# A change to a kernel

A Trainium2 kernel in raw Bass. Each change is traced through the code before it is run; then its result is given, and at the end why.

## The inputs

From the reference program:

~~~python
kernel_name = 'mk_adaln_ffn_d2_seqx_r4_a31d63'
~~~

The reference program's inputs, by name, type and shape:

~~~text
x: float32 [32, 64, 1024]
itok_B_0_15: int32 [32]
L0_cond_weights: float32 [16, 64, 64]
L0_ffn_w12: float32 [2048, 1024]
L0_ffn_b12: float32 [2048]
L0_ffn_w3: float32 [1024, 1024]
L0_ffn_b3: float32 [1024]
L1_cond_W: float32 [1024, 1024]
L1_cond_lora_A: float32 [16, 1024, 16]
L1_cond_lora_B: float32 [16, 16, 1024]
L1_ffn_W_org: float32 [1024, 1024]
L1_ffn_lora_down: float32 [8, 1024, 64]
L1_ffn_lora_up: float32 [8, 64, 1024]
L1_ffn_lora_keys: float32 [8, 128]
L1_ffn_Wq: float32 [128, 1024]
~~~

## The kernel

This version passes the check below. Parts that the changes do not touch are left out, as marked.

~~~python
from contextlib import ExitStack
import concourse.bass as bass
from concourse import mybir
from concourse.alu_op_type import AluOpType as ALU
F32 = mybir.dt.float32
F32R = mybir.dt.float32r
I32 = mybir.dt.int32
ACT = mybir.ActivationFunctionType
AX_X = mybir.AxisListType.X
P = 128
B, S, D = 32, 64, 1024
K = D // P
HALVES = 2
TOK = B * S // HALVES
TN = 512
TILES = TOK // TN
BT = TN // S
BH = TOK // S
PAIRS = BH // 2
RANK = 16
E, ER = 8, 64
KE = E * ER // P
NCOND = 16
WARM = 5
KEY = 128
SCORE_SCALE = 1.0 / (S * KEY ** 0.5)
IN_X = (0, 2, 3, 4)
TO_BLOCK = (0, 0, 2, 3, 1, 3, 2)
ENDS = (1, 4, 6, 5)
E_BANK = (6, 4, 6, 4, 6, 0, 2)
E_ADDS = ((), ((0, 0),), ((2, 2),), ((3, 2),), ((1, 3),), ((3, 3), (2, 2)), ((2, 2),))
E_ENDS = ((1, 0), (4, 0), (6, 0), (5, 0))
KINDS = ("up0", "up1", "down", "lin", "exp", "expup")
STAGES = [(h, kind) for h in range(HALVES) for kind in KINDS]
NSTAGE = len(STAGES)
PRODUCTS = [(s, i) for s in range(NSTAGE) for i in range(7)]
LAST = len(PRODUCTS) - 1
FIRST = [PRODUCTS.index((s, 0)) for s in range(NSTAGE)]
UPS = ("up0", "up1")
def kind_of(n):
    return STAGES[PRODUCTS[n][0]][1]
def groups_in(n):
    return 6 if kind_of(n) == "exp" else 4
def chunks_in(n):
    return 2 if kind_of(n) == "expup" else 4
def stage_of(h, kind):
    return h * len(KINDS) + KINDS.index(kind)
def phase_of(h, kind, i):
    return FIRST[stage_of(h, kind)] + i
def lora_in_product(n):
    return kind_of(n) == "lin" and PRODUCTS[n][1] in ENDS
def lora_count(n):
    s, i = PRODUCTS[n]
    return 4 * STAGES[s][0] + sorted(ENDS).index(i) + 1
def groups_of(j):
    return range(2 * j, 2 * j + 2)
LORA = 3
S_PLACE, S_AFTER = {}, {}
T_ID, T_LAST, T_WHEN = {}, [], {}
# ... lines 60 to 69 left out
    _users.update((_half, _n) for _half in _halves)
# ... lines 71 to 76 left out
def t_halves(n, when):
    return [half for half in T_ID if T_WHEN[half] == (n, when)]
def s_split_beside(n):
    if kind_of(n) == "exp" and PRODUCTS[n][1] == 6:
        return [n + 1, n + 2]
    if n == LAST or kind_of(n + 1) == "up0" and PRODUCTS[n][1] == 6 or kind_of(n) == "expup" and PRODUCTS[n][1] == 0:
        return []
    return [n + 1]
def t_half_of(n, g):
    return 0 if kind_of(n) == "expup" else g // 2
# ... lines 87 to 107 left out
def act_first(n):
    i = PRODUCTS[n][1]
    if kind_of(n) in UPS and i in (0, 2, 3) or kind_of(n) == "lin" and i in IN_X:
        return [("snap", n, 0)] + ([("silu", n - 1, g) for g in groups_of(1)] if kind_of(n) in UPS and i == 2 else [])
    return []
def act_snaps(n):
    i = PRODUCTS[n][1]
    if kind_of(n) in UPS and i in (0, 2, 3) or kind_of(n) == "lin" and i in IN_X:
        return [("snap", n, 1)]
    return [("esnap", n, 0), ("esnap", n, 2)] if kind_of(n) == "exp" and i == 0 else []
def act_silus(n):
    i = PRODUCTS[n][1]
    if kind_of(n) in UPS and i == 1:
        return [("silu", n, g) for g in groups_of(0)]
    return [("silu", n, g) for g in range(4)] if kind_of(n) in UPS and i == 6 else []
def dve_half(n, j):
    i, kind = PRODUCTS[n][1], kind_of(n)
    if kind in UPS:
        if i in (1, 5, 6):
            return [("add", n, j)]
        return [("gate", n, g) for g in groups_of(j)] if i == 4 else []
    if kind == "down":
        return [("add", n, j)] if i in (0, 2, 3) else [("addb", n, g) for g in groups_of(j)]
    if kind == "lin":
        return [("add", n, j)] if i in (1, 5, 6) else []
    return [("add", n, j)]
def dve_after(n):
    i, kind = PRODUCTS[n][1], kind_of(n)
    if kind == "exp":
        return [("eadd", n, k) for k in range(len(E_ADDS[i]))] + ([("scale", n, 2)] if i == 6 else [])
    return [] if kind == "expup" and i == 6 else dve_half(n, 1)
def dve_post(n):
    i, kind = PRODUCTS[n][1], kind_of(n)
    if kind in UPS and i == 6:
        return [("gate", n, g) for g in range(4)]
    return [("scale", n, 3)] if kind == "exp" and i == 5 else []
def dve_own(n):
    kind, i = kind_of(n), PRODUCTS[n][1]
    if n == LAST:
        return [[("add one", n, g) for g in groups_of(j)] for j in range(2)]
    if kind == "exp" or kind == "expup" and i == 6:
        return [dve_half(n, 0), dve_half(n, 1)]
    return [dve_half(n, 0), []]
MIX_LATE = (6, 7)
MIX_BETWEEN = {(2, 3): (0, 1), (3, 3): (2, 3), (5, 3): (4, 5), (6, 2): (6, 7)}
def mix_bank(h, c):
    return ((0, 2, 4, 6, 4, 6, 4, 6) if h == 0 else (4, 6, 4, 6, 0, 2, 0, 2))[c]
def by_quarters(h, c):
    return h > 0 or c in MIX_LATE
def dve_scales(n):
    return [("scale", n, 0), ("scale", n, 1)] if kind_of(n) == "exp" and PRODUCTS[n][1] == 5 else []
GROUP_AT, SNAP_AT, SUM_AT, TMADE_AT, LOAD_AT = {}, {}, {}, {}, {}
# ... lines 160 to 167 left out
        SUM_AT[_what] = len(SUM_AT) + 1
    for _what in t_sums_beside(_n):
        TMADE_AT[_what] = len(TMADE_AT) + 1
W_LOADS = {"exp": (("11", 0), ("22", 3), ("12", 1), ("21", 2), ("21 again", 0)), "expup": (("lower", 3), ("upper", 1))}
E_LOADS = (("11", 0), ("12", 1), ("21", 2), ("22", 3), ("21 again", 0))
# ... lines 173 to 177 left out
W_BUFFER = {"11": 0, "12": 1, "21": 2, "22": 3, "21 again": 0, "lower": 3, "upper": 1}
def e_load_at(h, block):
    return 16 * ((2 * h + (2 if block == "21 again" else 1)) if E_LOADS_BUFFER[block] == 0 else h + 1)
E_LOADS_BUFFER = dict(E_LOADS)
def group_end(n):
    return GROUP_AT[n, groups_in(n) - 1]
def t_at(n, j):
    return T_ID[n, j] + 1
S_ORDER = {"S1": 1, "S2": 2, "S4": 3, "S3": 4}
def s_at(s, name):
    return 4 * s + S_ORDER[name]
def build(nc, x_pairs, x_t, idx, cond_t, b_upgate, b_down, lora_a, lora_b, keys_t, wq_t,
# ... lines 190 to 192 left out
    with ExitStack() as ctx:
        def sb(name, shape, dt=F32):
            return ctx.enter_context(nc.sbuf_tensor(name, shape, dt))
        def sem(name):
            return ctx.enter_context(nc.semaphore(name))
        r = sb("r", [P, 10, 4 * TN])
        s_hi, s_lo = sb("s_hi", [P, 2, 4 * TN], F32R), sb("s_lo", [P, 2, 4 * TN], F32R)
        t_hi, t_lo = sb("t_hi", [P, 4, 8 * P], F32R), sb("t_lo", [P, 4, 8 * P], F32R)
# ... lines 201 to 218 left out
        banks = ctx.enter_context(nc.psum_tensor("banks", [P, 8, TN], F32))
# ... lines 220 to 228 left out
        a_raw = r[:, 8, :].rearrange("p (t n) -> p t n", t=TILES)
        up_w11, up_w21, up_w12, up_w22 = (w[:, b, j * 8 * P:(j + 1) * 8 * P] for b in (3, 1) for j in range(2))
        up_t1, up_t2 = we[:, 2, :], we[:, 3, :]
        t2_sb = we[:, 2:4, :].rearrange("p b n -> p (b n)")
        ones = r[:, 5, 0:3 * P]
        idx_loaded = sem("idx_loaded")
        cond_loaded = sem("cond_loaded")
        small_loaded = sem("small_loaded")
        wq_loaded = sem("wq_loaded")
        ones_made, mix_zeroed = sem("ones_made"), sem("mix_zeroed")
        consts_made, masks_made = sem("consts_made"), sem("masks_made")
        mix_made = [sem("mix_made0"), sem("mix_made1"), sem("mix_made2")]
        x_loaded = [sem(f"x_loaded{c}") for c in range(PAIRS)]
        mixed_full = sem("mixed_full")
        mixed_copied = sem("mixed_copied")
        w_loaded = [sem(f"w_loaded{b}") for b in range(4)]
        we_loaded = [sem(f"we_loaded{b}") for b in range(4)]
        t_made = sem("t_made")
        t_hi_done, t_ready = sem("t_hi_done"), sem("t_ready")
        s_made = sem("s_made")
        s_hi_done, s_ready = sem("s_hi_done"), sem("s_ready")
        first_hi_done, first_ready = sem("first_hi_done"), sem("first_ready")
        group_done = sem("group_done")
        snapped, summed = sem("snapped"), sem("summed")
        xres_loaded = [sem(f"xres_loaded{b}") for b in range(4)]
        a_gathered = [sem(f"a_gathered{t}") for t in range(TILES)]
        b_gathered = sem("b_gathered")
        a_laid = sem("a_laid")
        b_diffed = sem("b_diffed")
        lora_hi_done, lora_ready = sem("lora_hi_done"), sem("lora_ready")
        xr_full, xr_ready = sem("xr_full"), sem("xr_ready")
        lora_crossed = sem("lora_crossed")
        y_summed = sem("y_summed")
        y_cleared = sem("y_cleared")
        parts_full, parts_copied = sem("parts_full"), sem("parts_copied")
        spread_made = sem("spread_made")
        q_full, q_copied = sem("q_full"), sem("q_copied")
        scores_full = sem("scores_full")
        max_done, bias_done, exp_done = sem("max_done"), sem("bias_done"), sem("exp_done")
        inv_done, rows_done = sem("inv_done"), sem("rows_done")
        coef_full, coef_ready = sem("coef_full"), sem("coef_ready")
        stored, stored_last = [sem(f"stored{b}") for b in range(4)], sem("stored_last")
        def first_block(h, own):
            return (0 if h == 0 else 4) if own else (4 if h == 0 else 0)
        def act_blocks(s):
            h, kind = STAGES[s]
            if kind == "expup":
                return [e_block(b) for b in range(4)]
            base = first_block(h, kind in ("up0", "up1", "lin"))
            return [r[:, base + b, :] for b in range(4)]
        def out_blocks(s):
            h, kind = STAGES[s]
            p, q = first_block(h, True), first_block(h, False)
            if kind in UPS:
                sub = int(kind[2])
                return [r[:, q + sub, :], None, r[:, q + 2 + sub, :], r[:, 8, :]]
            if kind == "lin":
                return [r[:, q + b, :] for b in range(4)]
            return [r[:, p + b, :] for b in range(4)]
        def x_pair(c):
            place = st[:, c // 2, :] if c < 4 else r[:, 6 + c // 2, :]
            return place[:, c % 2 * D:(c % 2 + 1) * D]
        def e_block(b):
            return r[:, 8 + b // 2, (b % 2) * 2 * TN:(b % 2 + 1) * 2 * TN]
        def bank_of(n, g):
            s, i = PRODUCTS[n]
            if g >= 4:
                return E_BANK[i] + g - 4
            return g if i in IN_X else 4 + g
        def half_banks(n, j):
            return banks[:, bank_of(n, 2 * j):bank_of(n, 2 * j) + 2, :].rearrange("p b m -> p (b m)")
        def to_block(n):
            return TO_BLOCK[PRODUCTS[n][1]]
        def half_block(n, j):
            return out_blocks(PRODUCTS[n][0])[to_block(n)][:, j * 2 * TN:(j + 1) * 2 * TN]
        def group_block(n, g, b=None):
            return out_blocks(PRODUCTS[n][0])[to_block(n) if b is None else b][:, g * TN:(g + 1) * TN]
        def w_half(b, j):
            return w[:, b, j * 8 * P:(j + 1) * 8 * P]
        def t_source(n, j):
            s, i = PRODUCTS[n]
            kind = STAGES[s][1]
            if kind == "expup":
                return (up_w11, up_w21, up_t2, up_t1, up_w22, up_w12, up_w21)[i]
            if j == 2:
                return we[:, (0, 2, 2, 0, 3, 1, 0)[i], :]
            if kind == "exp":
                return w_half((0, 2, 2, 0, 3, 1, 0)[i], j)
            return t2_sb[:, j * 8 * P:(j + 1) * 8 * P] if i == 2 else w_half((0, 2, 0, 0, 3, 1, 2)[i], j)
        def s_sums(s):
            return (we[:, 0, :], we[:, 1, :]) if STAGES[s][1] == "expup" else (st[:, 0, :], st[:, 1, :])
        def lora_source(n):
            i = PRODUCTS[n][1]
            t, col = (1 if i >= 5 else 0), (0 if i in (1, 6) else 4 * P)
            return lora_b_sb[:, t, col:col + 4 * P], xr[:, t, :]
        def lora_place(parts, n):
            slot = T_ID[n, LORA] % 4
            return parts[:, slot, 0:4 * P], parts[:, slot, 4 * P:6 * P]
        def s_place(n):
            slot, half = S_PLACE[n]
            return slot, slice(half * 2 * TN, (half * 2 + chunks_in(n)) * TN)
        def s_source(n):
            s, i = PRODUCTS[n]
            a = act_blocks(s)
            lower, upper = s_sums(s)
            return (a[0], a[1], upper, lower, upper, lower, a[3])[i]
# ... lines 335 to 349 left out
        def wait_taken(eng, n, g):
            i, j = PRODUCTS[n][1], g // 2
            if g >= 4:
                if i == 0:
                    eng.wait_ge(snapped, SNAP_AT["esnap", n, 2])
                else:
                    eng.wait_ge(summed, SUM_AT["eadd", n, len(E_ADDS[i]) - 1])
                return
            if ("snap", n, j) in SNAP_AT:
                eng.wait_ge(snapped, SNAP_AT["snap", n, j])
            for what in (("add", n, j), ("addb", n, g)):
                if what in SUM_AT:
                    eng.wait_ge(summed, SUM_AT[what])
            if i == 4 and ("gate", n, g) in SUM_AT:
                eng.wait_ge(summed, SUM_AT["gate", n, g])
        def make_mixing(eng, copy, half, blocks):
            with eng.Fori(0, PAIRS // 2) as i:
                for parity, j in blocks:
                    rows = slice(j * S, (j + 1) * S)
                    v = eng.value_load(idx_sb[0:1, bass.ds(i * 4 + (half * BH + parity * 2 + j), 1)],
                                       min_val=0, max_val=NCOND - 1)
                    eng.wait_ge(cond_loaded, 16)
                    copy(mix[rows, bass.ds(i * 2 + parity, 1), rows].rearrange("p a m -> p (a m)"),
                         cond_sb[0:S, bass.ds(v, 1), :].rearrange("p a m -> p (a m)")).then_inc(
                        mix_made[j * (1 + parity)], 1)
        def sync_engine(sp):
            sp.dma_start(cond_sb[0:S, :, :], cond_t).then_inc(cond_loaded, 16)
            def load_w(s, block):
                h, kind = STAGES[s]
                b = W_BUFFER[block]
                if block == "21 again":
                    sp.wait_ge(t_ready, t_at(phase_of(h, "exp", 3), 1))
                elif kind == "expup":
                    sp.wait_ge(t_ready, t_at(phase_of(h, "exp", 4 if block == "lower" else 5), 1))
                    if block == "lower":
                        sp.wait_ge(t_made, TMADE_AT[s - 1, "T3", 1])
                elif s > 0 and STAGES[s - 1][1] == "expup":
                    e = phase_of(h - 1, "exp", 0)
                    if block == "11":
                        sp.wait_ge(t_ready, t_at(e + 6, 1))
                    elif block == "21":
                        sp.wait_ge(t_made, TMADE_AT[s - 2, "T4", 1])
                        sp.wait_ge(t_ready, t_at(e + 2, 1))
                    else:
                        sp.wait_ge(t_ready, t_at(FIRST[s - 1] + (6 if block == "22" else 5), 0))
                elif s > 0:
                    sp.wait_ge(t_ready, t_at(FIRST[s - 1] + {"11": 3, "22": 4, "12": 5, "21": 6}[block], 1))
                    if block == "22":
                        sp.wait_ge(t_made, TMADE_AT[s - 1, "T3", 1])
                sp.dma_start(w[:, b, :], w_dram[kind][row_of[block]]).then_inc(w_loaded[b], 16)
            def load_we(h, block):
                b = E_LOADS_BUFFER[block]
                lin, e = stage_of(h, "lin"), phase_of(h, "exp", 0)
                if block == "21 again":
                    sp.wait_ge(t_ready, t_at(e + 3, 2))
                elif b >= 2:
                    sp.wait_ge(t_ready, t_at(FIRST[lin] + 2, 1))
                    sp.wait_ge(t_made, TMADE_AT[lin, "T4", 1])
                elif h > 0:
                    sp.wait_ge(t_ready, t_at(phase_of(h - 1, "exp", 6), 2))
                    sp.wait_ge(s_ready, phase_of(h - 1, "expup", 5) + 1)
                sp.dma_start(we[:, b, :], w_expin[row_of[block]]).then_inc(we_loaded[b], 16)
            def load_x(h, c):
                if h > 0:
                    last = ("exp", 5) if c < 2 else ("exp", 4) if c < 4 else ("expup", 5 if c < 6 else 6)
                    sp.wait_ge(s_ready, phase_of(h - 1, *last) + 1)
                sp.dma_start(x_pair(c), x_pairs[h * PAIRS + c]).then_inc(x_loaded[c], 16)
            def load_xres(h, b):
                up = stage_of(h, "up1")
                if b == 3:
                    sp.wait_ge(s_ready, FIRST[up] + 6 + 1)
                else:
                    sp.wait_ge(s_made, s_at(up, "S4" if b == 1 else "S3"))
                m, t = b % 2, b // 2
                src = x_t[m * 4:(m + 1) * 4, :, h * TOK + t * TN:h * TOK + (t + 1) * TN]
                sp.dma_start(r[:, first_block(h, True) + b, :].rearrange("p (k n) -> p k n", n=TN),
                             src.rearrange("k p n -> p k n")).then_inc(xres_loaded[b], 16)
            def gather_a(h):
                sp.wait_ge(summed, SUM_AT["gate", phase_of(h, "up1", 6), 3])
                for t in range(TILES):
                    with sp.Fori(0, BT) as b:
                        v = sp.value_load(idx_sb[0:1, bass.ds(b + (h * BH + t * BT), 1)], min_val=0, max_val=NCOND - 1)
                        sp.dma_start(a_raw[:, t, bass.ds(b * P, P)], lora_a[v]).then_inc(a_gathered[t], 16)
            def gather_b(h):
                sp.wait_ge(a_laid, (h + 1) * TILES)
                for b in range(BH):
                    v = sp.value_load(idx_sb[0:1, h * BH + b:h * BH + b + 1], min_val=0, max_val=NCOND - 1)
                    rows = slice(b % BT * RANK, (b % BT + 1) * RANK)
                    sp.dma_start(lora_b_sb[rows, b // BT, :], lora_b[v]).then_inc(b_gathered, 16)
            for c in range(1, 4):
                load_x(0, c)
            load_w(0, "11")
            for c in range(4, PAIRS):
                load_x(0, c)
            for block in ("21", "12", "22"):
                load_w(0, block)
            sp.wait_ge(idx_loaded, 16)
            for s in range(NSTAGE):
                h, kind = STAGES[s]
                if kind in ("up0", "up1", "down", "lin"):
                    if kind == "down":
                        gather_a(h)
                    if kind == "lin":
                        load_we(h, "11")
                        load_we(h, "12")
                    load_w(s + 1, "11")
                    if kind == "up1":
                        load_xres(h, 1)
# ... lines 458 to 470 left out
                    if kind == "up0" and h == 0:
                        sp.wait_ge(mix_made[0], 2 * PAIRS)
                        for parity in range(2):
                            sp.wait_ge(mix_made[1 + parity], 2 * (PAIRS // 2))
                        sp.dma_start(wq_sb, wq_t).then_inc(wq_loaded, 16)
                elif kind == "exp":
                    load_w(s, "21 again")
                    load_we(h, "21 again")
                    load_w(s + 1, "lower")
                    load_w(s + 1, "upper")
                    if h + 1 < HALVES:
                        for c in (2, 3, 0, 1):
                            load_x(h + 1, c)
                        load_w(s + 2, "21")
                        load_w(s + 2, "11")
                elif h + 1 < HALVES:
                    for c in range(4, PAIRS):
                        load_x(h + 1, c)
                    load_w(s + 1, "12")
                    load_w(s + 1, "22")
            for g in range(4):
                sp.wait_ge(summed, SUM_AT["add one", LAST, g])
                sp.dma_start(out_t[g, :, TOK + TN:TOK + 2 * TN], group_block(LAST, g)).then_inc(stored_last, 16)
            for b in range(4):
                sp.wait_ge(stored[b], (2 if b == 2 else 4) * 16)
            sp.wait_ge(stored_last, 4 * 16)
        def pool_engine(pool):
            pool.wait_ge(idx_loaded, 16)
            make_mixing(pool, pool.tensor_copy, 0, [(0, 0), (1, 0)])
            for dst, src in ((b_up_sb, b_upgate), (b_dn_sb, b_down), (keys_sb, keys_t)):
                pool.dma_start(dst[:, :], src).then_inc(small_loaded, 16)
            pool.memset(mask[:, :], 1.0).then_inc(consts_made, 1)
            pool.memset(same[:, :], 0.0).then_inc(consts_made, 1)
            pool.memset(y_sum[:, :, :], 0.0).then_inc(y_cleared, 1)
            pool.wait_ge(consts_made, 2)
            pool.affine_select(out=mask[:, :], in_=mask[:, :], compare_op=ALU.is_ge, fill=0.0, base=0,
                               pattern=[[-RANK, BT]], channel_multiplier=1).then_inc(consts_made, 1)
            pool.wait_ge(consts_made, 3)
            pool.affine_select(out=mask[:, :], in_=mask[:, :], compare_op=ALU.is_ge, fill=0.0, base=RANK - 1,
                               pattern=[[RANK, BT]], channel_multiplier=-1).then_inc(consts_made, 1)
            for c in range(4):
                pool.wait_ge(consts_made, 4 + c)
                pool.affine_select(out=same[:, :], in_=same[:, :], compare_op=ALU.not_equal, fill=1.0, base=-32 * c,
                                   pattern=[[0, 3], [-1, BH]], channel_multiplier=1).then_inc(consts_made, 1)
            pool.wait_ge(mixed_full, PAIRS)
            make_mixing(pool, pool.tensor_copy, 1, [(0, 0), (1, 0)])
            pool.wait_ge(mix_made[0], 2 * PAIRS)
            make_mixing(pool, pool.tensor_copy, 1, [(0, 1), (1, 1)])
            for parity in range(2):
                pool.wait_ge(mix_made[1 + parity], 2 * (PAIRS // 2))
            def store(h, u, j):
                b, n = TO_BLOCK[u], phase_of(h, "expup", u)
                pool.wait_ge(summed, SUM_AT["add", n, j])
                m, t = b % 2, b // 2
                k = m * 4 + 2 * j
                dst = out_t[k:k + 2, :, h * TOK + t * TN:h * TOK + (t + 1) * TN].rearrange("k p n -> p k n")
                src = r[:, first_block(h, True) + b, j * 2 * TN:(j + 1) * 2 * TN].rearrange("p (k n) -> p k n", n=TN)
                pool.dma_start(dst, src).then_inc(stored[b], 16)
            for h in range(HALVES):
                pool.wait_ge(b_gathered, (h + 1) * BH * 16)
                pool.tensor_tensor(lora_b_sb[:, 1, 0:4 * P], lora_b_sb[:, 1, 0:4 * P], lora_b_sb[:, 1, 4 * P:],
                                   ALU.subtract).then_inc(b_diffed, 1)
                pool.wait_ge(group_done, group_end(phase_of(h, "lin", 6)))
                pool.memset(spread, 0.0).then_inc(spread_made, 1)
                pool.wait_ge(spread_made, 3 * h + 1)
                pool.memset(xr[0:BH, 1, P:P + S], 1.0).then_inc(spread_made, 1)
                pool.memset(xr[2 * BH:3 * BH, 1, P + S:2 * P], 1.0).then_inc(spread_made, 1)
                for u in (1, 4, 5, 6) if h == 0 else (1, 4, 5):
                    store(h, u, 0)
                    store(h, u, 1)
        def tensor_engine(pe):
            def product(n, g, p, start, stop):
                out = banks[:, bank_of(n, g), :]
                at, slot = ((g * 2 if kind_of(n) == "expup" else g % 2 * 4) + p) * P, T_ID[n, t_half_of(n, g)] % 4
                w_hi, w_lo = t_hi[:, slot, at:at + P], t_lo[:, slot, at:at + P]
                slot, cols = s_place(n)
                cols = slice(cols.start + p * TN, cols.start + (p + 1) * TN)
                x_hi, x_lo = s_hi[:, slot, cols], s_lo[:, slot, cols]
                pe.matmul(out, w_hi, x_hi, start=start, stop=False, skip_group_check=True)
                pe.matmul(out, w_hi, x_lo, start=False, stop=False, skip_group_check=True)
                return pe.matmul(out, w_lo, x_hi, start=False, stop=stop, skip_group_check=True)
            def wait_bank_free(n, g):
                s, i = PRODUCTS[n]
                h, kind = STAGES[s]
                if kind == "expup" and i == 0:
                    wait_taken(pe, phase_of(h, "exp", 5 if g < 2 else 6), 4 + g % 2)
                elif g >= 4:
                    if i == 0:
                        wait_taken(pe, phase_of(h, "lin", 6), g - 2)
                    elif i == 1:
                        wait_taken(pe, n, g - 4)
                    elif i == 2:
                        wait_taken(pe, n - 1, g - 2)
                    elif i < 5:
                        wait_taken(pe, n - 2, g)
                        if i == 4 and g == 5:
                            pe.wait_ge(exp_done, h + 1)
                    elif i == 5:
                        wait_taken(pe, n - 1, g - 4)
                    else:
                        wait_taken(pe, n - 2, g - 2)
                        if g == 5:
                            pe.wait_ge(coef_ready, h + 1)
                elif kind == "up0" and i < 2 and h == 0:
                    pe.wait_ge(mixed_copied, (1, 7)[i] + g // 2)
                elif kind == "up0" and i == 0:
                    pe.wait_ge(mixed_copied, h * PAIRS + 7 + g // 2)
                elif kind == "up0" and i == 1:
                    wait_taken(pe, phase_of(h - 1, "expup", 6), g)
                elif i == 0:
                    wait_taken(pe, FIRST[s - 1] + 4, g)
                elif i == 1:
                    if kind == "exp" and g >= 2:
                        wait_taken(pe, n - 1, g + 2)
                    else:
                        wait_taken(pe, FIRST[s - 1] + 6, g)
                    if kind == "lin" and g in (0, 3):
                        pe.wait_ge(xr_ready, h * TILES + (1 if g == 0 else 2))
                elif i == 5 and kind == "exp":
                    wait_taken(pe, *((n - 2, g + 4) if g < 2 else (n - 1, g + 2)))
                else:
                    wait_taken(pe, n - {2: 2, 3: 1, 4: 1, 5: 4, 6: 1}[i], g)
                    if kind == "expup" and i == 5 and h + 1 < HALVES:
                        pe.wait_ge(mixed_copied, (h + 1) * PAIRS + 3 + g // 2)
            def lora_out(n):
                s, i = PRODUCTS[n]
# ... lines 597 to 625 left out
            def wait_mixing(h, c):
                pe.wait_ge(mix_made[0], h * PAIRS + c + 1)
                pe.wait_ge(mix_made[1 + c % 2], h * (PAIRS // 2) + c // 2 + 1)
                pe.wait_ge(x_loaded[c], (h + 1) * 16)
            def mixing():
                for c in range(PAIRS - len(MIX_LATE)):
                    bank = mix_bank(0, c)
                    wait_mixing(0, c)
                    if c >= 4:
                        pe.wait_ge(mixed_copied, c - 1)
                    out = banks[:, bank:bank + 2, :].rearrange("p a (k m) -> p (a k) m", m=P)
                    for k in range(K):
                        last = pe.matmul(out[:, k, :], x_pair(c)[:, k * P:(k + 1) * P], mix[:, c, :], start=True, stop=True)
                    last.then_inc(mixed_full, 1)
            def mixing_between(h, pairs):
                for c in pairs:
# ... lines 642 to 647 left out
                    for k in range(K):
                        for q in range(2):
                            for j in range(2):
                                rows, cols = slice(j * S, (j + 1) * S), slice(q * S, (q + 1) * S)
                                last = pe.matmul(banks[cols, bank + j, k * S:(k + 1) * S],
                                                 x_pair(c)[rows, k * P + q * S:k * P + (q + 1) * S],
                                                 mix[rows, c, rows], start=True, stop=True, skip_group_check=True)
                    last.then_inc(mixed_full, 1)
            def route(n, g):
                s, i = PRODUCTS[n]
                h = STAGES[s][0]
                if (i, g) == (3, 5):
# ... lines 660 to 662 left out
                    for k in range(K):
                        rows = slice(32 * (k % 4), 32 * (k % 4 + 1))
                        last = pe.matmul(router[rows, 0:KEY], y_sum[:, k, :], wq_sb[:, k * KEY:(k + 1) * KEY],
                                         start=(k < 4), stop=(k >= 4), skip_group_check=True)
                    last.then_inc(parts_full, 1)
                if (i, g) == (4, 0):
                    pe.wait_ge(parts_copied, h + 1)
                    pe.wait_ge(consts_made, 8)
                    pe.matmul(router[:, P:P + 3 * BH], q_parts, same[:, :], start=True, stop=True).then_inc(q_full, 1)
                if (i, g) == (4, 1):
                    pe.wait_ge(q_copied, h + 1)
                    pe.wait_ge(small_loaded, 48)
                    pe.matmul(router[0:3 * BH, 2 * P:2 * P + E], q_sb[:, :], keys_sb[:, :],
                              start=True, stop=True).then_inc(scores_full, 1)
                if (i, g) == (5, 1):
                    wait_taken(pe, n - 1, 3)
                    pe.wait_ge(rows_done, 2 * (h + 1))
                    pe.wait_ge(spread_made, 3 * (h + 1))
                    pe.matmul(coef_bank[:, 0:KE * BH], spread, coef_rows.rearrange("q k b -> q (k b)"),
                              start=True, stop=True).then_inc(coef_full, 1)
            pe.wait_ge(ones_made, 1)
            for _ in range(WARM):
                pe.matmul(banks[:, 7, 0:2 * P], ones[:, 0:P], ones[:, P:3 * P], start=True, stop=True)
            pe.wait_ge(mix_zeroed, 2)
            for n in range(LAST + 1):
                s, i = PRODUCTS[n]
                h, kind = STAGES[s]
                if n == 0:
                    mixing()
                if kind == "lin" and i < 2:
                    lora_in(h, i, (4, 7)[i])
                lora = lora_in_product(n)
                for g in range(groups_in(n)):
                    if n == 0:
                        pe.wait_ge(first_ready, 1)
                    else:
                        pe.wait_ge(s_ready, n + 1)
                    pe.wait_ge(t_ready, t_at(n, t_half_of(n, g)))
                    wait_bank_free(n, g)
                    fresh = g >= 4 or i in (0, 1, 5)
                    begun = lora and g >= 2
                    for p in range(chunks_in(n)):
                        if n == 0 and p == 2:
                            pe.wait_ge(s_ready, 1)
                        last = product(n, g, p, fresh and p == 0 and not begun, p == chunks_in(n) - 1)
                    if lora and g == 1:
                        pe.wait_ge(lora_ready, lora_count(n))
                        pe.wait_ge(t_ready, t_at(n, LORA))
                        wait_bank_free(n, 2)
                        wait_bank_free(n, 3)
                        lora_out(n)
                    elif not lora or g >= 2:
                        last.then_inc(group_done, 1)
                    if kind == "exp":
                        route(n, g)
                    if n == 0 and g == 1:
                        mixing_between(0, MIX_LATE)
                    if kind == "expup" and h + 1 < HALVES and (i, g) in MIX_BETWEEN:
                        mixing_between(h + 1, MIX_BETWEEN[i, g])
        def scalar_engine(act):
            act.dma_start(idx_sb[:, :], idx).then_inc(idx_loaded, 16)
            act.dma_start(x_pair(0), x_pairs[0]).then_inc(x_loaded[0], 16)
            def s_split(n):
                s, i = PRODUCTS[n]
                if S_AFTER[n] >= 0:
                    act.wait_ge(group_done, group_end(S_AFTER[n]))
                if i in (0, 1, 6):
                    wait_block(act, s, {0: 0, 1: 1, 6: 3}[i])
                else:
                    act.wait_ge(s_made, s_at(s, {2: "S2", 3: "S1", 4: "S4", 5: "S3"}[i]))
                slot, cols = s_place(n)
                act.copy(s_hi[:, slot, cols], s_source(n)).then_inc(s_hi_done, 1)
            def t_split(beside, when, which=(0, 1, 2, LORA)):
                for n, j in t_halves(beside, when):
# ... lines 737 to 740 left out
                    if T_ID[n, j] >= 4:
                        act.wait_ge(group_done, GROUP_AT[T_LAST[T_ID[n, j] - 4]])
                    if j == LORA:
                        act.wait_ge(b_gathered, (h + 1) * BH * 16)
                        if i == 6:
                            act.wait_ge(b_diffed, h + 1)
                        act.wait_ge(xr_ready, h * TILES + (2 if i >= 5 else 1))
                        (b, x), (b_hi, x_hi) = lora_source(n), lora_place(t_hi, n)
                        act.copy(b_hi, b).then_inc(lora_hi_done, 1)
                        act.copy(x_hi, x).then_inc(t_hi_done, 1)
                        continue
                    if i not in (0, 1, 4):
                        act.wait_ge(t_made, TMADE_AT[s, {2: "T2", 3: "T1", 5: "T3", 6: "T4"}[i], j])
                    elif kind == "expup":
                        block = "upper" if i == 4 else "lower"
                        act.wait_ge(w_loaded[W_BUFFER[block]], LOAD_AT[s, block])
                    else:
                        block = {0: "11", 1: "21", 4: "22"}[i]
                        if j < 2:
                            act.wait_ge(w_loaded[W_BUFFER[block]], LOAD_AT[s, block])
                        else:
                            act.wait_ge(we_loaded[E_LOADS_BUFFER[block]], e_load_at(h, block))
                    act.copy(t_hi[:, T_ID[n, j] % 4, :], t_source(n, j)).then_inc(t_hi_done, 1)
            def take(whats):
                for op, n, at in whats:
                    s, i = PRODUCTS[n]
                    h, kind = STAGES[s]
                    if op == "snap":
                        act.wait_ge(group_done, GROUP_AT[n, 2 * at + 1])
                        if kind in UPS and h > 0 and i in (0, 2):
                            act.wait_ge(stored[TO_BLOCK[i] // 2 * 2 + int(kind[2])], 32)
                        if kind == "up1" and i == 3:
                            act.wait_ge(summed, SUM_AT["gate", n - 7 + 3, 3])
                        act.copy(half_block(n, at), half_banks(n, at)).then_inc(snapped, 1)
                    elif op == "esnap":
                        act.wait_ge(group_done, GROUP_AT[n, 5])
                        act.copy(e_block(at), half_banks(n, 2)).then_inc(snapped, 1)
                    else:
                        act.wait_ge(small_loaded, 48)
                        act.wait_ge(summed, SUM_AT["add", n, at // 2])
                        m = int(kind[2]) * 4 + at
                        act.activation(group_block(n, at), group_block(n, at), ACT.Silu,
                                       bias=b_up_sb[:, m:m + 1]).then_inc(snapped, 1)
            def copy_mixed(h, c):
                t, bank = c // (PAIRS // 2), mix_bank(h, c)
                act.wait_ge(mixed_full, h * PAIRS + c + 1)
                base = first_block(h, True) + 2 * t
                dst = r[:, base:base + 2, :].rearrange("p a (k n) -> p (a k) n", n=TN)
                dst, src = dst[:, :, c % 4 * P:(c % 4 + 1) * P], banks[:, bank:bank + 2, :]
                if not by_quarters(h, c):
                    src = src.rearrange("p a (k m) -> p (a k) m", m=P)
                else:
                    dst, src = dst.rearrange("p k (j m) -> p j k m", m=S), src.rearrange("p j (k m) -> p j k m", m=S)
                act.copy(dst, src).then_inc(mixed_copied, 1)
            def mixing():
# ... lines 796 to 801 left out
                first, rest = slice(cols.start, cols.start + 2 * TN), slice(cols.start + 2 * TN, cols.stop)
                act.copy(s_hi[:, slot, first], s_source(0)[:, 0:2 * TN]).then_inc(first_hi_done, 1)
                act.copy(s_hi[:, slot, rest], s_source(0)[:, 2 * TN:]).then_inc(s_hi_done, 1)
                t_split(-1, 0, (1,))
                copy_mixed(0, 4)
                copy_mixed(0, 5)
            def lay_a(h, t):
                act.wait_ge(a_gathered[t], (h + 1) * BT * 16)
                act.copy(lora_a_sb[:, t, :, :].rearrange("p k (b c) -> p k b c", c=RANK),
                         a_raw[:, t, :].rearrange("p (b k c) -> p k b c", k=K, c=RANK)).then_inc(a_laid, 1)
# ... lines 812 to 845 left out
        def vector_engine(dve):
            def lo(out, value, hi):
                return dve.tensor_tensor(out, value, hi.bitcast(F32), ALU.subtract)
# ... lines 849 to 858 left out
            def s_split(n):
                dve.wait_ge(s_hi_done, n + 1)
                slot, cols = s_place(n)
                lo(s_lo[:, slot, cols], s_source(n), s_hi[:, slot, cols]).then_inc(s_ready, 1)
# ... lines 863 to 954 left out
            def take(whats):
                for op, n, at in whats:
                    s, i = PRODUCTS[n]
                    h, kind = STAGES[s]
                    if op == "add":
                        dve.wait_ge(group_done, GROUP_AT[n, 2 * at + 1])
                        if kind in UPS or kind == "lin":
                            dve.wait_ge(snapped, SNAP_AT["snap", n - {1: 1, 5: 2, 6: 4}[i], at])
                        elif kind == "down":
                            dve.wait_ge(xres_loaded[TO_BLOCK[i]], (h + 1) * 16)
                        elif kind == "expup" and i in (0, 2, 3, 4):
                            dve.wait_ge(summed, SUM_AT["add", phase_of(h, "exp", ENDS[TO_BLOCK[i]]), at])
                        elif i in (1, 5, 6):
                            dve.wait_ge(summed, SUM_AT["add", n - {1: 1, 5: 2, 6: 4}[i], at])
                        dve.tensor_tensor(half_block(n, at), half_banks(n, at), half_block(n, at),
                                          ALU.add).then_inc(summed, 1)
                    elif op == "add one":
                        dve.wait_ge(group_done, GROUP_AT[n, at])
                        dve.wait_ge(summed, SUM_AT["add", n - 4, at // 2])
                        dve.tensor_tensor(group_block(n, at), banks[:, bank_of(n, at), :], group_block(n, at),
                                          ALU.add).then_inc(summed, 1)
                    elif op == "addb":
                        dve.wait_ge(group_done, GROUP_AT[n, at])
                        dve.wait_ge(small_loaded, 48)
                        if i == 4:
                            dve.wait_ge(xres_loaded[1], (h + 1) * 16)
                        else:
                            dve.wait_ge(summed, SUM_AT["add", n - {1: 1, 5: 2, 6: 4}[i], at // 2])
                        m = TO_BLOCK[i] % 2 * 4 + at
                        dve.scalar_tensor_tensor(out=group_block(n, at), in0=banks[:, bank_of(n, at), :],
                                                 scalar=b_dn_sb[:, m:m + 1], in1=group_block(n, at),
                                                 op0=ALU.add, op1=ALU.add).then_inc(summed, 1)
                    elif op == "eadd":
                        to, base = E_ADDS[i][at]
                        dve.wait_ge(group_done, GROUP_AT[n, 5])
                        if i < 3:
                            dve.wait_ge(snapped, SNAP_AT["esnap", n - i, base])
                        else:
                            dve.wait_ge(summed, SUM_AT["eadd", n - 1, len(E_ADDS[i - 1]) - 1])
                        dve.tensor_tensor(e_block(to), half_banks(n, 2), e_block(base), ALU.add).then_inc(summed, 1)
                    elif op == "gate":
                        m = K + int(kind[2]) * 4 + at
                        if i == 4:
                            dve.wait_ge(group_done, GROUP_AT[n, at])
                            dve.wait_ge(snapped, SNAP_AT["silu", n - 3, at])
                            up, gate = banks[:, bank_of(n, at), :], group_block(n, at, 0)
                        else:
                            dve.wait_ge(snapped, SNAP_AT["silu", n, at])
                            dve.wait_ge(summed, SUM_AT["add", n - 1, at // 2])
                            up, gate = group_block(n, at, 3), group_block(n, at, 2)
                        dve.wait_ge(small_loaded, 48)
                        dve.scalar_tensor_tensor(out=gate, in0=up, scalar=b_up_sb[:, m:m + 1], in1=gate,
                                                 op0=ALU.add, op1=ALU.mult).then_inc(summed, 1)
                    else:
                        dve.wait_ge(coef_ready, h + 1)
                        made, k = E_ENDS[at]
                        dve.wait_ge(summed, SUM_AT["eadd", FIRST[s] + made, k])
                        t, m = at // 2, at % 2
                        block = e_block(at).rearrange("p (k b n) -> p k b n", k=2, n=S)
                        by = coef[:, 2 * m:2 * m + 2, t * BT:(t + 1) * BT].unsqueeze(3).to_broadcast([P, 2, BT, S])
                        dve.tensor_tensor(block, block, by, ALU.mult).then_inc(summed, 1)
            def mask_xr(h, t, bank):
                dve.wait_ge(masks_made, 1)
                dve.wait_ge(xr_full, h * TILES + t + 1)
                rows = banks[:, bank, 0:P].unsqueeze(1).to_broadcast([P, 2, P])
                dve.tensor_tensor(xr[:, t, :].rearrange("p (q b n) -> p q b n", q=2, b=2),
                                  rows.rearrange("p q (b n) -> p q b n", b=2),
                                  half_mask[:, :].rearrange("p (q b) -> p q b", q=2).unsqueeze(3).to_broadcast(
                                      [P, 2, 2, S]), ALU.mult).then_inc(xr_ready, 1)
            def sum_y(s, b):
                wait_block(dve, s, b)
                dve.wait_ge(y_cleared, 1)
                t, m = b // 2, b % 2
                dve.tensor_reduce(y_sum[:, m * 4:(m + 1) * 4, t * BT:(t + 1) * BT],
                                  act_blocks(s)[b].rearrange("p (k b n) -> p k b n", k=4, n=S),
                                  AX_X, ALU.add).then_inc(y_summed, 1)
            def copy_parts(h):
                dve.wait_ge(parts_full, h + 1)
                dve.tensor_copy(q_parts, router[:, 0:KEY]).then_inc(parts_copied, 1)
            def copy_q(h):
                dve.wait_ge(q_full, h + 1)
                dve.tensor_copy(q_sb[:, :], router[:, P:P + 3 * BH]).then_inc(q_copied, 1)
            def largest(h):
                dve.wait_ge(scores_full, h + 1)
                dve.reduce_max(smax[:, :], router[0:3 * BH, 2 * P:2 * P + E], AX_X).then_inc(max_done, 1)
                dve.wait_ge(max_done, h + 1)
                dve.tensor_scalar(sbias[:, :], smax[:, :], -SCORE_SCALE, None, ALU.mult).then_inc(bias_done, 1)
            def soften(h):
                dve.wait_ge(exp_done, h + 1)
                dve.reciprocal(sinv[:, :], ssum[:, :]).then_inc(inv_done, 1)
                dve.wait_ge(inv_done, h + 1)
                for odd, rows in enumerate((slice(0, 2 * BH), slice(2 * BH, 3 * BH))):
                    n_rows = rows.stop - rows.start
                    dve.scalar_tensor_tensor(
                        out=coef_rows[rows, :, :], in0=same[rows, 0:BH].unsqueeze(1).to_broadcast([n_rows, KE, BH]),
                        scalar=sinv[rows, :],
                        in1=sexp[rows, :].rearrange("q (k o) -> q k o", o=2)[:, :, odd:odd + 1].to_broadcast(
                            [n_rows, KE, BH]), op0=ALU.mult, op1=ALU.mult).then_inc(rows_done, 1)
            def copy_coef(h):
                dve.wait_ge(coef_full, h + 1)
                dve.tensor_copy(coef[:, :, :].rearrange("p k b -> p (k b)"),
                                coef_bank[:, 0:KE * BH]).then_inc(coef_ready, 1)
# ... lines 1057 to 1144 left out
            def _(sp):
                sync_engine(sp)
            @block.gpsimd
            def _(pool):
                pool_engine(pool)
            @block.tensor
            def _(pe):
                tensor_engine(pe)
            @block.scalar
            def _(act):
                scalar_engine(act)
            @block.vector
            def _(dve):
                vector_engine(dve)
def kernel(x, itok_B_0_15, L0_cond_weights, L0_ffn_w12, L0_ffn_b12, L0_ffn_w3, L0_ffn_b3,
# ... lines 1160 to 1164 left out
    def blocks(wt, pairs, groups):
        wt = np.asarray(wt).reshape(2, pairs, P, 2, groups, P)
        return wt.transpose(0, 3, 2, 4, 1, 5).reshape(4, P, groups * pairs * P)
# ... lines 1168 to 1192 left out
    args = {name: nc.dram_tensor(name + "_in", a.shape, mybir.dt.from_np(a.dtype), kind="ExternalInput").ap()
            for name, a in ins.items()}
    out_t = nc.dram_tensor("out_t", (K, P, B * S), F32, kind="ExternalOutput").ap()
    build(nc, out_t=out_t, **args)
# ... lines 1197 to 1200 left out
~~~

## The check

Each version is built for the chip and then run in the instruction-level simulator with its race detector on. The run must end, and the outputs must be finite and agree with the reference within bounds. A version can fail by a data race, a semaphore race, a deadlock, NaN or inf, wrong values, a read of memory that it has not written, or a refusal by the build. The simulator fills memory that was never written with NaN and refuses most reads of bytes that still belong to an earlier tile.

## Change 1, to the kernel above

~~~diff
--- before.py
+++ after.py
@@ -241,6 +241,7 @@
         x_loaded = [sem(f"x_loaded{c}") for c in range(PAIRS)]
         mixed_full = sem("mixed_full")
         mixed_copied = sem("mixed_copied")
+        w_first_loaded = sem("w_first_loaded")
         w_loaded = [sem(f"w_loaded{b}") for b in range(4)]
         we_loaded = [sem(f"we_loaded{b}") for b in range(4)]
         t_made = sem("t_made")
@@ -249,6 +250,7 @@
         s_hi_done, s_ready = sem("s_hi_done"), sem("s_ready")
         first_hi_done, first_ready = sem("first_hi_done"), sem("first_ready")
         group_done = sem("group_done")
+        tail_done, tail_summed, tail_moved = sem("tail_done"), sem("tail_summed"), sem("tail_moved")
         snapped, summed = sem("snapped"), sem("summed")
         xres_loaded = [sem(f"xres_loaded{b}") for b in range(4)]
         a_gathered = [sem(f"a_gathered{t}") for t in range(TILES)]
@@ -438,8 +440,10 @@
                     sp.dma_start(lora_b_sb[rows, b // BT, :], lora_b[v]).then_inc(b_gathered, 16)
             for c in range(1, 4):
                 load_x(0, c)
-            load_w(0, "11")
-            for c in range(4, PAIRS):
+            sp.dma_start(w_half(0, 0), w_up0[0][:, 0:8 * P]).then_inc(w_first_loaded, 16)
+            load_x(0, 4)
+            sp.dma_start(w_half(0, 1), w_up0[0][:, 8 * P:]).then_inc(w_loaded[0], 16)
+            for c in range(5, PAIRS):
                 load_x(0, c)
             for block in ("21", "12", "22"):
                 load_w(0, block)
@@ -488,12 +492,19 @@
                         load_x(h + 1, c)
                     load_w(s + 1, "12")
                     load_w(s + 1, "22")
-            for g in range(4):
+            for g in range(3):
                 sp.wait_ge(summed, SUM_AT["add one", LAST, g])
                 sp.dma_start(out_t[g, :, TOK + TN:TOK + 2 * TN], group_block(LAST, g)).then_inc(stored_last, 16)
+            for half in range(2):
+                cols, at = slice(half * 2 * P, (half + 1) * 2 * P), TOK + TN + half * 2 * P
+                if half == 0:
+                    sp.wait_ge(tail_summed, 1)
+                else:
+                    sp.wait_ge(summed, SUM_AT["add one", LAST, 3])
+                sp.dma_start(out_t[3, :, at:at + 2 * P], group_block(LAST, 3)[:, cols]).then_inc(stored_last, 16)
             for b in range(4):
                 sp.wait_ge(stored[b], (2 if b == 2 else 4) * 16)
-            sp.wait_ge(stored_last, 4 * 16)
+            sp.wait_ge(stored_last, 5 * 16)
         def pool_engine(pool):
             pool.wait_ge(idx_loaded, 16)
             make_mixing(pool, pool.tensor_copy, 0, [(0, 0), (1, 0)])
@@ -549,6 +560,21 @@
                 pe.matmul(out, w_hi, x_hi, start=start, stop=False, skip_group_check=True)
                 pe.matmul(out, w_hi, x_lo, start=False, stop=False, skip_group_check=True)
                 return pe.matmul(out, w_lo, x_hi, start=False, stop=stop, skip_group_check=True)
+            def last_group(n, g):
+                slot, cols = s_place(n)
+                pe.wait_ge(tail_moved, 1)
+                wait_taken(pe, n - 2, 0)
+                for half, signal in enumerate((tail_done, group_done)):
+                    out = banks[:, 0 if half else bank_of(n, g), half * 2 * P:(half + 1) * 2 * P]
+                    for p in range(chunks_in(n)):
+                        at, w_slot = (g * 2 + p) * P, T_ID[n, 0] % 4
+                        at_x = cols.start + p * TN + half * 2 * P
+                        w_hi, w_lo = t_hi[:, w_slot, at:at + P], t_lo[:, w_slot, at:at + P]
+                        x_hi, x_lo = s_hi[:, slot, at_x:at_x + 2 * P], s_lo[:, slot, at_x:at_x + 2 * P]
+                        pe.matmul(out, w_hi, x_hi, start=half == 1 and p == 0, stop=False, skip_group_check=True)
+                        pe.matmul(out, w_hi, x_lo, start=False, stop=False, skip_group_check=True)
+                        last = pe.matmul(out, w_lo, x_hi, start=False, stop=p == chunks_in(n) - 1, skip_group_check=True)
+                    last.then_inc(signal, 1)
             def wait_bank_free(n, g):
                 s, i = PRODUCTS[n]
                 h, kind = STAGES[s]
@@ -701,6 +727,9 @@
                     wait_bank_free(n, g)
                     fresh = g >= 4 or i in (0, 1, 5)
                     begun = lora and g >= 2
+                    if (n, g) == (LAST, 3):
+                        last_group(n, g)
+                        continue
                     for p in range(chunks_in(n)):
                         if n == 0 and p == 2:
                             pe.wait_ge(s_ready, 1)
@@ -756,7 +785,9 @@
                         act.wait_ge(w_loaded[W_BUFFER[block]], LOAD_AT[s, block])
                     else:
                         block = {0: "11", 1: "21", 4: "22"}[i]
-                        if j < 2:
+                        if (n, j) == (0, 0):
+                            act.wait_ge(w_first_loaded, 16)
+                        elif j < 2:
                             act.wait_ge(w_loaded[W_BUFFER[block]], LOAD_AT[s, block])
                         else:
                             act.wait_ge(we_loaded[E_LOADS_BUFFER[block]], e_load_at(h, block))
@@ -969,10 +1000,22 @@
                         dve.tensor_tensor(half_block(n, at), half_banks(n, at), half_block(n, at),
                                           ALU.add).then_inc(summed, 1)
                     elif op == "add one":
+                        dve.wait_ge(summed, SUM_AT["add", n - 4, at // 2])
+                        block, bank = group_block(n, at), banks[:, bank_of(n, at), :]
+                        if at == 0:
+                            dve.wait_ge(group_done, group_end(n - 1))
+                            dve.wait_ge(summed, SUM_AT["add", n - 4, 1])
+                            held, rest = group_block(n, 3)[:, 2 * P:], banks[:, bank_of(n, 3), 2 * P:]
+                            dve.tensor_tensor(held, rest, held, ALU.add).then_inc(tail_moved, 1)
+                        if at == 3:
+                            first = slice(0, 2 * P)
+                            dve.wait_ge(tail_done, 1)
+                            dve.tensor_tensor(block[:, first], bank[:, first], block[:, first],
+                                              ALU.add).then_inc(tail_summed, 1)
+                            dve.wait_ge(tail_moved, 1)
+                            block, bank = block[:, 2 * P:], banks[:, 0, 2 * P:]
                         dve.wait_ge(group_done, GROUP_AT[n, at])
-                        dve.wait_ge(summed, SUM_AT["add", n - 4, at // 2])
-                        dve.tensor_tensor(group_block(n, at), banks[:, bank_of(n, at), :], group_block(n, at),
-                                          ALU.add).then_inc(summed, 1)
+                        dve.tensor_tensor(block, bank, block, ALU.add).then_inc(summed, 1)
                     elif op == "addb":
                         dve.wait_ge(group_done, GROUP_AT[n, at])
                         dve.wait_ge(small_loaded, 48)
~~~

### Trace

1. The diff, hunk by hunk.
 - New semaphores `w_first_loaded`, `tail_done`, `tail_summed` and `tail_moved`.
 - SP prologue: `load_w(0, "11")` becomes two DMAs, `w_half(0, 0)` on `w_first_loaded` and `w_half(0, 1)` on `w_loaded[0]`, with `load_x(0, 4)` between them.
 - SP end: output group 3 is stored as two 256-column DMAs; the `stored_last` target becomes 5*16.
 - PE: `last_group` replaces the product loop for `(LAST, 3)`, using banks 7 and 0.
 - ACT `t_split`: half `(0, 0)` waits `w_first_loaded`.
 - DVE `add one`: an extra add at group 0 (bank 7 upper columns), and group 3 split in two.

2. Weight split, counts. `w_loaded[0]` still receives 16 for this load, now from the second half, so later `LOAD_AT` thresholds keep their meaning. Half 0 has columns 0:8P and half 1 the rest; `blocks` makes rows of `groups * pairs * P`, and `w_half` covers 8P each. The dictionary `w_dram`, `row_of` and the rest of `build`'s signature are left out, so the name `w_up0` and row 0 cannot be checked in print; `w_expin[...]` is used directly in the same style.

3. Does anyone read `w_half(0, 0)` on the strength of `w_loaded[0]` alone? The Trainium skill's DMA page says two DMAs are not ordered by their queue, so the second half may land first. ACT's hi copy of `(0, 0)` waits `w_first_loaded` at 16. The DVE bodies of the lo split and `t_sum` are left out. What is printed: `t_source` gives `w_half(0, j)` both to product 0 and to the i=3 sum, so T1 lies in buffer 0, where block 11 was. It can be made there only after product 0's split of that block is finished, and that split comes after ACT's wait. The next DMA into buffer 0 waits `t_at(FIRST[0] + 3, 1)`, later still. No unordered reader shows.

4. Moving the second half behind `load_x(0, 4)`: for h = 0 `load_x` has no wait, so SP cannot stall. x pairs 1 to 3, 4, then 5 to 7 are each issued once, with pair 0 from ACT; all eight are loaded. No cycle.

5. The last product: LAST is h = 1, `expup`, i = 6. `bank_of` gives 4+g, so group 3 is bank 7. `fresh` is false for i = 6, so the old code accumulated onto product 5, also in banks 4 to 7. `TO_BLOCK[6]` is 2, and `first_block(1, True)` is 4, so the destination is `r[:, 6, 1536:2048]`.
 The value needed is block + P5 + P6. For columns 0:256, P6 goes to bank 7 with `start=False` onto P5, and DVE adds bank 7. For columns 256:512, DVE first adds P5 from bank 7 into the block, PE writes P6 alone to bank 0, and DVE adds bank 0. Each term counts once.

6. Start flags. In half 0, `start=half == 1 and p == 0` is false throughout; product 5 was fresh, so bank 7's bits are set on these columns and P6 adds. In half 1, p = 0 starts bank 0 and the following five matmuls accumulate. The start clears all bits of bank 0 in the quadrants; is another group open there? Bank 0 was last used by i = 4, group 0, closed two products ago; products 5 and 6 use banks 4 to 7, and `MIX_BETWEEN` runs only for `h + 1 < HALVES`. None is open.

7. Bank 0 reuse: is its DVE reader finished? `wait_taken(pe, n - 2, 0)` has i = 4, j = 0. `dve_half` gives `("add", LAST-2, 0)` for expup, so the wait is on that `summed` entry, whose instruction reads banks 0 and 1. The write after read is ordered.

8. Bank 7 against the early DVE read. The move waits `group_end(n - 1)`, so all of product 5 is in PSUM. Meanwhile PE may run groups 0, 1 and 2 in banks 4 to 6, which are other banks. PE's group 3 begins only after `pe.wait_ge(tail_moved, 1)` and after `wait_bank_free(n, 3)`, which waits for `("add", n-1, 1)`. Then `tail_done` is raised by the last of half 0's six matmuls; PE moves to bank 0 while DVE reads bank 7. The collision rule goes by bank and quadrant, and the banks differ. At the end DVE reads `banks[:, 0, 2 * P:]` after `group_done` reaches `GROUP_AT[n, 3]`, raised by half 1's last matmul.

9. Operand indices. Chunks p = 0, 1; weight offset `(3*2 + p) * P` = 6P, 7P of an 8P slot, as in `product`; `T_ID[n, 0]` agrees with `t_half_of` = 0. Moving columns are `cols.start + p*512 + half*256`, 256 wide, inside the 1024 of the slot. `s_ready` and `t_ready` were waited for earlier in the same loop pass. Output is 256 fp32 in one bank. The types are those of `product`; legal.

10. Could the new waits lock? PE's group 3 waits for the move, which sits in DVE's handling of group 0, ahead of that entry's wait on `GROUP_AT[n, 0]`. The move needs product 5 and `("add", n-4, 0/1)`, all from earlier products. PE groups 0 to 2 do not need `tail_moved`. At group 3, DVE needs `tail_done`, PE's half 0, whose needs were met at group 0. No cycle.

11. DVE neighbours. The VectorE page warns that queue order does not make a read after write safe. The move reads `held`, written by `("add", n-4, 1)`: explicit wait. Group 3's first part reads columns 0:256, covered by the wait on `at // 2` = 1. Its second part reads `held` after `tail_moved` >= 1. Each add has one PSUM input and one SBUF input, both starting at partition 0, so the one-PSUM-input limit holds.

12. Other readers of block 6: Pool's `store` at h = 1 runs u = 1, 4, 5, that is blocks 0, 1 and 3, so the early write to `held` meets no DMA. ACT's `s_split` sources in expup are `e_block`s in rows 8 and 9, or the sums in `we`. Clear.

13. Counts. `summed` rises once per `add one` entry, the extra adds using `tail_moved` and `tail_summed`; `SUM_AT` holds. `group_done` rises once for `(LAST, 3)`, and `continue` skips the ordinary increment. Each new semaphore has one increment. Does the skipped tail of the loop matter? `lora`, `route` and `mixing_between` do not apply to expup with h = 1.

14. Final stores. SP stores groups 0 to 2, then columns 0:256 after `tail_summed`, then 256:512 after the group 3 sum. DVE's concurrent write is to the other columns. Three plus two DMAs give 5*16, and only the full total is waited for. The output columns at TOK+TN and TOK+TN+256 tile the old range.

15. Weighing. The riskiest new access is the fresh write to bank 0 with P5's remainder moved early; `wait_taken(pe, n - 2, 0)` and `pe.wait_ge(tail_moved, 1)` close it. What stays unseen is the omitted T-sum code that might rely on `w_loaded[0]`, and the name `w_up0`. The printed lines forecast a pass.

Verdict before the run: it passes the check (chance of passing: 88 in 100).

### Result

The version passed the check. It also gave the right result on a Trainium2 chip.

## Why change 1 passed

A near version failed with a data race:

~~~text
PsumBankConflict: PSUM bank conflict (core 0): DVE READ(banks) and the earlier PE WRITE(banks) both use PSUM bank 7, partitions 0-31, and nothing orders them: the earlier instruction is PE instruction #4753 and engine DVE is only synchronized with PE instructions through #4747.
Prior Instruction I-7126 :  PE Matmult out=[dt.float32@banks_set+3840:[[4096, 128], [1, 256]]] in=[dt.float32r@s_hi_set+2816:[[4096, 128], [1, 256]], dt.float32r@t_lo_set+3968:[[4096, 128], [1, 128]]] start_tensor_calc=False stop_tensor_calc=True tile_size=(128, 128) tile_position=(0, 0)  update:S[group_done]++1
[cut]
~~~

From that version to this one (the hunks that bear on the fault; one other is left out):

~~~diff
--- before.py
+++ after.py
@@ -563,6 +563,8 @@
             def last_group(n, g):
                 slot, cols = s_place(n)
+                pe.wait_ge(tail_moved, 1)
+                wait_taken(pe, n - 2, 0)
                 for half, signal in enumerate((tail_done, group_done)):
-                    out = banks[:, bank_of(n, g), half * 2 * P:(half + 1) * 2 * P]
+                    out = banks[:, 0 if half else bank_of(n, g), half * 2 * P:(half + 1) * 2 * P]
                     for p in range(chunks_in(n)):
                         at, w_slot = (g * 2 + p) * P, T_ID[n, 0] % 4
@@ -570,5 +572,5 @@
                         w_hi, w_lo = t_hi[:, w_slot, at:at + P], t_lo[:, w_slot, at:at + P]
                         x_hi, x_lo = s_hi[:, slot, at_x:at_x + 2 * P], s_lo[:, slot, at_x:at_x + 2 * P]
-                        pe.matmul(out, w_hi, x_hi, start=False, stop=False, skip_group_check=True)
+                        pe.matmul(out, w_hi, x_hi, start=half == 1 and p == 0, stop=False, skip_group_check=True)
                         pe.matmul(out, w_hi, x_lo, start=False, stop=False, skip_group_check=True)
                         last = pe.matmul(out, w_lo, x_hi, start=False, stop=p == chunks_in(n) - 1, skip_group_check=True)
@@ -1001,4 +1003,9 @@
                         dve.wait_ge(summed, SUM_AT["add", n - 4, at // 2])
                         block, bank = group_block(n, at), banks[:, bank_of(n, at), :]
+                        if at == 0:
+                            dve.wait_ge(group_done, group_end(n - 1))
+                            dve.wait_ge(summed, SUM_AT["add", n - 4, 1])
+                            held, rest = group_block(n, 3)[:, 2 * P:], banks[:, bank_of(n, 3), 2 * P:]
+                            dve.tensor_tensor(held, rest, held, ALU.add).then_inc(tail_moved, 1)
                         if at == 3:
                             first = slice(0, 2 * P)
@@ -1006,5 +1013,6 @@
                             dve.tensor_tensor(block[:, first], bank[:, first], block[:, first],
                                               ALU.add).then_inc(tail_summed, 1)
-                            block, bank = block[:, 2 * P:], bank[:, 2 * P:]
+                            dve.wait_ge(tail_moved, 1)
+                            block, bank = block[:, 2 * P:], banks[:, 0, 2 * P:]
                         dve.wait_ge(group_done, GROUP_AT[n, at])
                         dve.tensor_tensor(block, bank, block, ALU.add).then_inc(summed, 1)
~~~

The easiest place to break was PSUM bank 7 at the very end. The last group is split so that DVE can add the first 256 columns while PE computes the other 256.

In the near version both halves wrote bank 7. After `tail_done`, DVE read bank 7 while half 1's matmuls wrote it. The message's write at `banks_set+3840` is 7*512 + 256, half 1's output. DVE was synchronized only through #4747, and the write is #4753, six later: two chunks of three matmuls. The DVE instruction is not named; likely it is the add that raises `tail_summed`.

The rule is the PSUM page's and the message's: accesses by two engines to one bank and quadrant need an order, even at disjoint columns.

`out = banks[:, 0 if half else bank_of(n, g), ...]` sends half 1 to bank 0. Bank 7's upper columns held product 5, so DVE adds them beforehand (`tail_moved`), and PE waits for that before any write there. `wait_taken(pe, n - 2, 0)` frees bank 0, `start=half == 1 and p == 0` makes it fresh, and DVE's last add reads `banks[:, 0, 2 * P:]`.

The trace in hindsight. The forecast was right. Step 8 decided it: DVE reads bank 7 while PE is in bank 0, and `tail_moved` orders the early read. Steps 5 to 7 support it by accounting for each term, the start flag and bank 0's earlier reader.



Step 3 partly rested on left-out lines: "It can be made there only after product 0's split of that block is finished" depends on the omitted sums and lo split. Step 2 left `w_up0` unseen. The successful build and run settle the name and show no unordered reader of the first weight half.

To carry over. When one PSUM group is split so that another engine drains the first part early, check that the remaining matmuls write another bank or another quadrant, not merely other columns. Then check who still owns that bank, its start flag, and where any partial sum left in the old bank is added.
